# RG-LRU plus MoE raw Bass kernel: output-projection and expert PSUM banks reassigned, first convolution tap moved to GpSimd, stage plans and slot arithmetic rescheduled

A Trainium2 kernel in raw Bass, reviewed for correctness before it was run.

## The reference

~~~python
import numpy as np
import jax
import jax.numpy as jnp
def _softmax(x, axis=-1):
    return jax.nn.softmax(x, axis=axis)
def _gelu(x):
    return jax.nn.gelu(x, approximate=True)
def _silu(x):
    return jax.nn.silu(x)
def _sigmoid(x):
    return jax.nn.sigmoid(x)
def _layernorm(x, axis=-1, eps=1e-05):
    m = jnp.mean(x, axis=axis, keepdims=True)
    v = jnp.var(x, axis=axis, keepdims=True)
    return (x - m) / jnp.sqrt(v + eps)
def _scatter_add(tgt, idx, src, axis=0):
    return tgt.at[idx].add(src)
def _segment_sum(src, seg, n):
    return jax.ops.segment_sum(src, seg, n)
kernel_name = 'mk_prb_d1_jaxref_r8_05ca56'
def setup_inputs(seed: int=0):
    np.random.seed(seed)
    _w = jnp.asarray
    def _L0_attn_setup():
        import jax, jax.numpy as jnp
        import numpy as np
        EPS = 1e-06
        def _causal_depthwise_conv(x, conv_w, conv_b):
            B, L, d = x.shape
            lhs = jnp.transpose(x, (0, 2, 1))
            out = jax.lax.conv_general_dilated(lhs, conv_w, window_strides=(1,), padding=[(3, 0)], feature_group_count=d, dimension_numbers=('NCH', 'OIH', 'NCH'))
            out = out + conv_b[None, :, None]
            return jnp.transpose(out, (0, 2, 1))
        key = jax.random.key(seed)
        ks = jax.random.split(key, 8)
        B, L, d = (4, 512, 128)
        x = jax.random.normal(ks[0], (B, L, d), dtype=jnp.float32)
        conv_w = jax.random.normal(ks[1], (d, 1, 4), dtype=jnp.float32) * 0.02
        conv_b = jnp.zeros((d,), dtype=jnp.float32)
        lim = 1.0 / np.sqrt(d)
        W_r = jax.random.uniform(ks[2], (d, d), jnp.float32, -lim, lim)
        b_r = jax.random.uniform(ks[3], (d,), jnp.float32, -lim, lim)
        W_i = jax.random.uniform(ks[4], (d, d), jnp.float32, -lim, lim)
        b_i = jax.random.uniform(ks[5], (d,), jnp.float32, -lim, lim)
        log_a = jnp.full((d,), 7.5, dtype=jnp.float32)
        W_out = jax.random.uniform(ks[6], (d, d), jnp.float32, -lim, lim)
        gamma = jnp.ones((d,), dtype=jnp.float32)
        return {'x': x, 'conv_w': conv_w, 'conv_b': conv_b, 'W_r': W_r, 'b_r': b_r, 'W_i': W_i, 'b_i': b_i, 'log_a': log_a, 'W_out': W_out, 'gamma': gamma}
    _L0_attn_in = _L0_attn_setup()
    def _L0_ffn_setup():
        import math
        import jax, jax.numpy as jnp
        import numpy as np
        B, S, D, F, E = (8, 256, 128, 512, 8)
        CAPACITY_FACTOR = 1.0
        key = jax.random.key(seed)
        k1, k2, k3, k4 = jax.random.split(key, 4)
        x = jax.random.normal(k1, (B, S, D), dtype=jnp.float32)
        Wr = jax.random.normal(k2, (D, E), dtype=jnp.float32) * (1.0 / math.sqrt(D))
        W1 = jax.random.normal(k3, (E, D, F), dtype=jnp.float32) * (1.0 / math.sqrt(D))
        W2 = jax.random.normal(k4, (E, F, D), dtype=jnp.float32) * (1.0 / math.sqrt(F))
        return {'x': x, 'Wr': Wr, 'W1': W1, 'W2': W2}
    _L0_ffn_in = _L0_ffn_setup()
    _d = {'L0_attn_x': _L0_attn_in['x'], 'L0_attn_conv_w': _L0_attn_in['conv_w'], 'L0_attn_conv_b': _L0_attn_in['conv_b'], 'L0_attn_W_r': _L0_attn_in['W_r'], 'L0_attn_b_r': _L0_attn_in['b_r'], 'L0_attn_W_i': _L0_attn_in['W_i'], 'L0_attn_b_i': _L0_attn_in['b_i'], 'L0_attn_log_a': _L0_attn_in['log_a'], 'L0_attn_W_out': _L0_attn_in['W_out'], 'L0_attn_gamma': _L0_attn_in['gamma'], 'L0_ffn_Wr': _L0_ffn_in['Wr'], 'L0_ffn_W1': _L0_ffn_in['W1'], 'L0_ffn_W2': _L0_ffn_in['W2']}
    _x0 = _d['L0_attn_x']
    _d['L0_attn_x'] = jax.random.normal(jax.random.fold_in(jax.random.key(seed), 1), (16, 256, 128), dtype=_x0.dtype)
    del _x0
    return _d
def reference(L0_attn_x, L0_attn_conv_w, L0_attn_conv_b, L0_attn_W_r, L0_attn_b_r, L0_attn_W_i, L0_attn_b_i, L0_attn_log_a, L0_attn_W_out, L0_attn_gamma, L0_ffn_Wr, L0_ffn_W1, L0_ffn_W2):
    def _L0_attn_ref(x, conv_w, conv_b, W_r, b_r, W_i, b_i, log_a, W_out, gamma):
        import jax, jax.numpy as jnp
        import numpy as np
        EPS = 1e-06
        def _causal_depthwise_conv(x, conv_w, conv_b):
            B, L, d = x.shape
            lhs = jnp.transpose(x, (0, 2, 1))
            out = jax.lax.conv_general_dilated(lhs, conv_w, window_strides=(1,), padding=[(3, 0)], feature_group_count=d, dimension_numbers=('NCH', 'OIH', 'NCH'))
            out = out + conv_b[None, :, None]
            return jnp.transpose(out, (0, 2, 1))
        B, L, d = x.shape
        x_conv = _causal_depthwise_conv(x, conv_w, conv_b)
        r_t = jax.nn.sigmoid(x_conv @ W_r.T + b_r)
        i_t = jax.nn.sigmoid(x_conv @ W_i.T + b_i)
        a_base = jax.nn.sigmoid(log_a)
        a_t = a_base[None, None, :] ** (8.0 * r_t)
        inp = i_t * x_conv
        scale = jnp.sqrt(jnp.clip(1.0 - a_t * a_t, 0.0))
        def step(h, ab):
            a, b = ab
            h = a * h + b
            return (h, h)
        xs = (jnp.moveaxis(a_t, 1, 0), jnp.moveaxis(scale * inp, 1, 0))
        h0 = jnp.zeros((B, d), dtype=x.dtype)
        _, hs = jax.lax.scan(step, h0, xs)
        out = jnp.moveaxis(hs, 0, 1)
        out = out @ W_out.T
        rms = jax.lax.rsqrt(jnp.mean(out * out, axis=-1, keepdims=True) + EPS)
        return out * rms * gamma
    def _L0_ffn_ref(x, Wr, W1, W2):
        import math
        import jax, jax.numpy as jnp
        import numpy as np
        B, S, D, F, E = (8, 256, 128, 512, 8)
        CAPACITY_FACTOR = 1.0
        b, s, d = x.shape
        t = b * s
        cap = max(math.ceil(t * CAPACITY_FACTOR / E), 1)
        xf = x.reshape(t, d)
        probs = jax.nn.softmax(xf.astype(jnp.float32) @ Wr, axis=-1)
        eidx = jnp.argmax(probs, axis=-1)
        p_tok = jnp.take_along_axis(probs, eidx[:, None], axis=1)[:, 0]
        onehot = jax.nn.one_hot(eidx, E, dtype=jnp.int32)
        rank_all = jnp.cumsum(onehot, axis=0) - onehot
        rank = jnp.take_along_axis(rank_all, eidx[:, None], axis=1)[:, 0]
        keep = rank < cap
        slot = jnp.where(keep, rank, cap)
        dispatch = jnp.zeros((E, cap + 1), dtype=jnp.int32).at[eidx, slot].set(jnp.arange(t, dtype=jnp.int32))
        valid = jnp.zeros((E, cap + 1), dtype=bool).at[eidx, slot].set(keep)
        dispatch = dispatch[:, :cap]
        valid = valid[:, :cap]
        xe = xf[dispatch]
        h = jnp.maximum(jnp.einsum('ecd,edf->ecf', xe, W1), 0.0)
        ye = jnp.einsum('ecf,efd->ecd', h, W2)
        pe = p_tok[dispatch]
        ye = ye * (pe * valid.astype(ye.dtype))[:, :, None]
        y = jnp.zeros((t, d), dtype=x.dtype).at[dispatch.reshape(-1)].add(ye.reshape(E * cap, d).astype(x.dtype))
        return y.reshape(b, s, d)
    x = L0_attn_x
    xn = _layernorm(x, axis=-1)
    x = x + _L0_attn_ref(xn, L0_attn_conv_w, L0_attn_conv_b, L0_attn_W_r, L0_attn_b_r, L0_attn_W_i, L0_attn_b_i, L0_attn_log_a, L0_attn_W_out, L0_attn_gamma) + _L0_ffn_ref(xn, L0_ffn_Wr, L0_ffn_W1, L0_ffn_W2)
    return x
_drawn_inputs = setup_inputs
def setup_inputs(seed=0):
    import zlib
    import numpy as np
    out = dict(_drawn_inputs(seed))
    spreads = {'L0_attn_conv_b': (0.0, 0.1), 'L0_attn_log_a': (7.5, 0.2), 'L0_attn_gamma': (1.0, 0.2)}
    factors = {'L0_attn_W_r': 6.597, 'L0_attn_b_r': 8.0, 'L0_attn_b_i': 2.676}
    for name, (base, spread) in spreads.items():
        noise = np.random.default_rng([zlib.crc32(name.encode()), seed]).standard_normal(out[name].shape)
        drawn = base * np.exp(spread * noise) if base else spread * noise
        out[name] = jnp.asarray(drawn.astype(out[name].dtype))
    for name, factor in factors.items():
        out[name] = (out[name] * factor).astype(out[name].dtype)
    return out
~~~

## The kernel before

This version passed the check below.

Parts that the change does not touch are left out, as marked.

~~~python
from contextlib import ExitStack
import concourse.bass as bass
from concourse import mybir
F32 = mybir.dt.float32
I32 = mybir.dt.int32
F16 = mybir.dt.float16
BF16 = mybir.dt.bfloat16
F32R = mybir.dt.float32r
ALU = mybir.AluOpType
ACT = mybir.ActivationFunctionType
AX_X = mybir.AxisListType.X
P = 128
B, L, D = 16, 256, 128
T = B * L
E, F = 8, 512
CAP = T // E
C = 4
J = T // C // P
NT = C * J
TC = T // C
SC = TC // L
HC = TC // 2
KF = F // P
WW = F + KF * D
NW = 4
ST = CAP // P
NS = E * ST
TAPS = 4
Q = P // C
NB = TC // Q
PARTS = 3
PART_STEP = 2.0 ** 11
LN_EPS = 1e-5
RMS_EPS = 1e-6
LOGA_FLOOR = -20.0
WR_T, WI_T, WO_T = 0, D, 2 * D
ROUTER = 3 * D
CONV_W = ROUTER + E
CONV_B, BIAS_R, BIAS_I, LOG_A = (CONV_W + TAPS + i for i in range(4))
NPAR = LOG_A + 1
def rglru_moe_kernel(nc, x, params, gamma, weights, xn_rows, out):
# ... lines 42 to 45 left out
    with ExitStack() as ctx:
        def sb(name, shape, dt=F32):
            return ctx.enter_context(nc.sbuf_tensor(name, shape, dt))
        def psum(name):
            return ctx.enter_context(nc.psum_tensor(name, [P, 512], F32))
        def sem(name):
            return ctx.enter_context(nc.semaphore(name))
# ... lines 53 to 92 left out
        onehot = sb("onehot", [P, E, NB], BF16)
        in_row = sb("in_row", [P, E])
        in_row16 = sb("in_row16", [P, E], BF16)
        blocks = sb("blocks", [P, E, NB])
        picked = sb("picked", [P, E, NB])
        first = sb("first", [P, NB])
        rank = sb("rank", [P, NB])
        keep = sb("keep", [P, NB])
        slot = sb("slot", [P, NB])
        over = sb("over", [P, NB])
        dslot = sb("dslot", [P, NB])
        small = sb("small", [P, 8, E])
        slot_i = sb("slot_i", [P, NB], I32)
        hi_i = sb("hi_i", [P, NB], I32)
        lo_i = sb("lo_i", [P, NB], I32)
        lo16 = sb("lo16", [P, NB], F16)
        hi16 = sb("hi16", [P, NB], F16)
        hi_eq = sb("hi_eq", [P, NS, NB], F16)
        hi_val = sb("hi_val", [P, NS, NB], F16)
# ... lines 112 to 125 left out
        gathered = x_tok
        attn = xn_tok
        tp = [psum("tp0"), psum("tp1")]
        gate = [psum("gate0"), psum("gate1")]
        hid = [psum("hid0"), psum("hid1")]
        two = ctx.enter_context(nc.psum_tensor("two", [P, 2 * HC], F32))
        yb, tb = two[:, 0:HC], two[:, HC:2 * HC]
        in_block = yb[:, 0:E * NB]
        before = tb[:, 0:E * NB]
        totals = tb[:, E * NB:E * NB + E]
        table = yb[:, 0:NS]
        p_table = yb[:, NS:NS + PARTS * NS]
        obank = gate
        hbank = [hid[0], hid[1], tp[1]]
        ybank = [tb, yb]
        def tile_of(e, s):
            if e == E - 1 and s >= 1:
                return hbank[s - 1][:, 0:D]
            return ybank[e % 2][:, s * D:(s + 1) * D]
        x_in = [sem(f"x_in{c}") for c in range(C)]
        x_first = sem("x_first")
        par_in = sem("par_in")
        gam_in = sem("gam_in")
        w_in = [sem(f"w_in{e}") for e in range(E)]
        w_hi_done = sem("w_hi_done")
        w_lo_done = sem("w_lo_done")
        xg_lo_done = sem("xg_lo_done")
        x_out = sem("x_out")
# ... lines 154 to 184 left out
        hi_part_done = sem("hi_part_done")
        p_table_done = sem("p_table_done")
        p_slot_done = sem("p_slot_done")
        coef = sem("coef")
        lna_act = sem("lna_act")
        conv_done = sem("conv_done")
        conv_dve = sem("conv_dve")
        conv_pool = sem("conv_pool")
        tap_done = sem("tap_done")
        gate_mm = sem("gate_mm")
        gate_free = sem("gate_free")
        tanh_r = sem("tanh_r")
        tanh_i = sem("tanh_i")
        decay_done = sem("decay_done")
        square_done = sem("square_done")
        clip_done = sem("clip_done")
        scale_done = sem("scale_done")
        gated_done = sem("gated_done")
        input_done = sem("input_done")
# ... lines 204 to 219 left out
        DVE_TILES = [(0,)] * (C - 2) + [(0, 1), (0, 1, 4, 5, 6)]
        ACT_TILES = [(1, 4, 5)] * (C - 2) + [(4, 5), (2,)]
        POOL_TILES = [(2, 3, 6, 7)] * (C - 1) + [(3, 7)]
# ... lines 223 to 243 left out
        EARLY_CONSTS = 3 + 1 + 4
        CONSTS = EARLY_CONSTS + 3
        POOL_CONV, PE_CONV = 2, 2
        WARM_UP = 28
        GATE_ORDER = (0, 2, 1, 3)
        def gate_count(c):
            return 4 * GATE_ORDER.index(c)
        def convolved(eng, c, half):
            if c < POOL_CONV:
                eng.wait_ge(conv_pool, (TAPS - 1) * (c + 1))
            elif 2 * c < 2 * POOL_CONV + PE_CONV:
                eng.wait_ge(conv_done, 2 * (c - POOL_CONV) + half + 1)
            else:
                eng.wait_ge(conv_dve, TAPS)
        PE_AT = {}
        PE_AFTER = {0: "g3", 3: "p0 p1", 4: "p2 p3", 5: "p4 p5", 6: "p6 p7"}
        ACT_AT = {0: "d0", 1: "d1", 2: "d3", 3: "s1 s2 s3", 4: "q0 q1", 5: "q2 q3", 6: "q4 q5"}
        ACT_AFTER = {0: "g3", 1: "d2", 2: "s0", 6: "q6 q7"}
        DVE_AT = {0: "g0", 1: "k0 g1", 2: "k1 g2", 3: "k3 r0", 4: "r1 o0", 5: "o2 o3", 6: "o4 o5"}
        DVE_LATE = {2: "k2 g3", 4: "o1 r2", 5: "r3"}
        DVE_AFTER = {6: "o6 o7"}
        BEFORE_ATTN = 6
        def stages(plan, e, names):
            for word in plan.get(e, "").split():
                names[word[0]](int(word[1:]))
        @block.gpsimd
        def _(pool):
            g = nc.gpsimd
            g.memset(eps[:, 0:1], LN_EPS).then_inc(consts, 1)
            g.memset(eps[:, 1:2], RMS_EPS).then_inc(consts, 1)
# ... lines 274 to 279 left out
            g.memset(bmask[:, :, :], 1.0).then_inc(fill, 1)
            pool.wait_ge(fill, 1)
            g.affine_select(out=ident[:, :], in_=ident[:, :], compare_op=ALU.not_equal, fill=1.0, base=0,
                            pattern=[[-1, P]], channel_multiplier=1).then_inc(consts, 1)
            def normalise(c):
                pool.wait_ge(nmr_done, c + 1)
                for j in POOL_TILES[c]:
                    t = c * J + j
                    g.tensor_scalar(xn_tok[:, t * D:(t + 1) * D], x_tok[:, t * D:(t + 1) * D], rstd[:, t:t + 1],
                                    nmr[:, t:t + 1], ALU.mult, ALU.add).then_inc(norm_pool, 1)
            pool.wait_ge(fill, 4)
            g.memset(emask[:, :, 0:1], 0.0).then_inc(consts, 1)
            g.memset(bmask[:, :, 0:1], 0.0).then_inc(consts, 1)
            g.iota(ecap[:, :], [[CAP, E]], base=0, channel_multiplier=0, **exact).then_inc(consts, 1)
            g.iota(iota_tok[:, :], [[Q, NB]], base=-T // 2, channel_multiplier=1, **exact).then_inc(consts, 1)
            g.iota(values[:, 0:P // 2, :], [[1, P // 2], [0, NB]], base=0, channel_multiplier=0,
                   **exact).then_inc(valued, 1)
            normalise(0)
            g.affine_select(out=same_q[:, :], in_=ones[:, :], compare_op=ALU.is_ge, fill=0.0, base=0,
                            pattern=in_q, channel_multiplier=1).then_inc(fill, 1)
            g.affine_select(out=earlier_q[:, :], in_=ones[:, :], compare_op=ALU.is_gt, fill=0.0, base=0,
                            pattern=[[Q, C], [0, Q]], channel_multiplier=-1).then_inc(consts, 1)
            normalise(1)
            pool.wait_ge(fill, 5)
            g.affine_select(out=same_q[:, :], in_=same_q[:, :], compare_op=ALU.is_ge, fill=0.0, base=Q - 1,
                            pattern=[[Q, C], [0, Q]], channel_multiplier=-1).then_inc(consts, 1)
            pool.wait_ge(consts, CONSTS - 1)
            g.tensor_scalar(below[:, :], same_q[:, :], -1.0, 0.0, ALU.mult, ALU.add).then_inc(fill, 1)
            pool.wait_ge(fill, 6)
            g.affine_select(out=below[:, :], in_=below[:, :], compare_op=ALU.is_ge, fill=0.0, base=0,
                            pattern=[[-1, P]], channel_multiplier=1).then_inc(consts, 1)
            normalise(2)
            added = [0]
            def conv(c):
                dst = xc[:, c * TC:(c + 1) * TC].rearrange("d (s l) -> d s l", l=L)
                for back in range(1, TAPS):
                    src = sca[:, back * TC:(back + 1) * TC].rearrange("d (s l) -> d s l", l=L)
                    pool.wait_ge(tap_done, TAPS * c + back + 1)
                    if back > 1:
                        pool.wait_ge(conv_pool, added[0])
                    added[0] += 1
                    g.tensor_tensor(dst[:, :, back:], dst[:, :, back:], src[:, :, 0:L - back],
                                    ALU.add).then_inc(conv_pool, 1)
            normalise(3)
            g.iota(values[:, P // 2:, :], [[1, P // 2], [0, NB]], base=P // 2, channel_multiplier=0,
                   **exact).then_inc(valued, 1)
            for c in range(POOL_CONV):
                conv(c)
            def gather(e):
                for s in range(e * ST, (e + 1) * ST):
                    g.indirect_dma_start(gathered[:, s * D:(s + 1) * D], None, xn_rows,
                                         bass.IndirectOffsetOnAxis(ap=idx[:, s:s + 1], axis=0)
                                         ).then_inc(gather_in[e], 16)
            def scatter(e):
                for s in range(e * ST, (e + 1) * ST):
                    pool.wait_ge(y_done, s + 1 if e == E - 1 else ST * (e + 1))
                    g.indirect_dma_start(out_rows, bass.IndirectOffsetOnAxis(ap=idx[:, s:s + 1], axis=0),
                                         gathered[:, s * D:(s + 1) * D], None,
                                         compute_op=ALU.add).then_inc(scattered, 16)
            pool.wait_ge(xn_out, 16 * C)
            pool.wait_ge(x_out, 16 * C)
            pool.wait_ge(idx_done, 1)
            for e in range(4):
                gather(e)
# ... lines 344 to 346 left out
            for e in range(4, BEFORE_ATTN):
                scatter(e)
            pool.wait_ge(scattered, 16 * ST * BEFORE_ATTN)
            for c in range(C):
                pool.wait_ge(attn_done, J * (c + 1))
                g.dma_start(chunk_rows(out_rows, c), attn[:, c * J * D:(c + 1) * J * D],
                            accum_op=ALU.add).then_inc(attn_out, 16)
            pool.wait_ge(attn_out, 16 * C)
            for e in range(BEFORE_ATTN, E):
                scatter(e)
            pool.wait_ge(scattered, 16 * NS)
        @block.tensor
        def _(pe):
            mm = nc.tensor.matmul
            pe.wait_ge(consts, 4)
            def router(n):
                c, half = n // 2, n % 2
                if n == 0:
                    pe.wait_ge(par_in, 16)
                    pe.wait_ge(psum_clear, 1)
                pe.wait_ge(xnT_done, 2 * (c + 1))
                return mm(two[c * Q:c * Q + E, half * HC:(half + 1) * HC], par[:, ROUTER:ROUTER + E],
                          xnT[:, c * TC + half * HC:c * TC + (half + 1) * HC], start=True, stop=True)
            for _ in range(WARM_UP):
                mm(hid[0][:, 0:P], ident[:, :], ident[:, :], start=True, stop=True)
            ROUTER_AFTER = {3: (0, 1), 5: (2, 3), 7: (4, 5)}
            for n in range(2 * C):
                normalised(pe, n // 2, n % 2)
                if n >= 2:
                    pe.wait_ge(xnT_done, n - 1)
                for i in range(4):
                    t = 4 * n + i
                    last = nc.tensor.transpose(tp[n % 2][:, i * P:(i + 1) * P],
                                               xn_tok[:, t * D:(t + 1) * D], ident[:, :])
                last.then_inc(tp_done, 1)
                for m in ROUTER_AFTER.get(n, ()):
                    router(m)
            router(2 * C - 2)
            router(2 * C - 1).then_inc(logits_done, 1)
            def conv(i):
                n = 2 * POOL_CONV + i
                if i == 0:
                    pe.wait_ge(diag_done, TAPS)
                elif i >= 2:
                    pe.wait_ge(conv_done, i - 1)
                cols = slice(n * HC, (n + 1) * HC)
                src = xnT[:, cols].rearrange("d (s l) -> d s l", l=L)
                dst = hid[i % 2][:, :].rearrange("d (s l) -> d s l", l=L)
                mm(hid[i % 2][:, :], diag[:, TAPS - 1, :], xnT[:, cols], start=True, stop=False)
                for back in range(1, TAPS):
                    last = mm(dst[:, :, back:], diag[:, TAPS - 1 - back, :], src[:, :, 0:L - back],
                              start=False, stop=(back == TAPS - 1))
                last.then_inc(conv_mm, 1)
            def gate_half(c, i):
                n = gate_count(c) + i
                convolved(pe, c, i % 2)
                if n >= 2:
                    pe.wait_ge(gate_free, n - 1)
                w = WR_T if i < 2 else WI_T
                mm(gate[n % 2][:, :], par[:, w:w + D], xc[:, c * TC + (i % 2) * HC:c * TC + (i % 2 + 1) * HC],
# ... lines 407 to 410 left out
            conv(0)
            pe.wait_ge(consts, CONSTS)
            pe.wait_ge(onehot_done, 1)
            oh = onehot[:, :, :].rearrange("p e b -> p (e b)")
            mm(in_block, same_q[:, :], oh, start=True, stop=True).then_inc(in_block_done, 1)
            mm(before, below[:, :], oh, start=True, stop=False)
            pe.wait_ge(row_done, 1)
            mm(before, earlier_q[:, :], in_row16[:, :].unsqueeze(2).to_broadcast([P, E, NB]), start=False, stop=True)
            mm(totals, ones[:, :], in_row16[:, :], start=True, stop=True).then_inc(before_done, 1)
            conv(1)
            gates(0)
            pe.wait_ge(hi_done, 1)
            for b in range(NB):
                pe.wait_ge(low_done, b // (NB // 2) + 1)
                last = mm(table, low_eq[:, :, b], hi_val[:, :, b], start=(b == 0), stop=(b == NB - 1))
            last.then_inc(table_done, 1)
            def p_pass():
                pe.wait_ge(hi_part_done, PARTS)
                for b in range(NB):
                    last = mm(p_table, low_eq[:, :, b], hi_part[:, :, :, b],
                              start=(b == 0), stop=(b == NB - 1))
                last.then_inc(p_table_done, 1)
            def turn(e):
                pe.wait_ge(gather_in[e], 16 * ST)
                if e >= 1:
                    pe.wait_ge(xg_lo_done, e)
                for i in range(ST):
                    s = e * ST + i
                    last = nc.tensor.transpose(tp[0][:, i * P:(i + 1) * P],
                                               gathered[:, s * D:(s + 1) * D], ident[:, :])
                last.then_inc(xg_tp, 1)
            def up(e):
                pe.wait_ge(xg_lo_done, e + 1)
                pe.wait_ge(w_lo_done, e + 1)
                if e == 0:
                    pe.wait_ge(conv_done, PE_CONV)
                for k in range(KF):
                    n = e * KF + k
                    if n >= 3:
                        pe.wait_ge(h_done, n - 2)
                    b = hbank[n % 3][:, :]
                    w = slice(k * P, (k + 1) * P)
                    mm(b, w_hi[:, e % 2, w], xg_hi[:, :], start=True, stop=False)
                    mm(b, w_hi[:, e % 2, w], xg_lo[:, :], start=False, stop=False)
                    mm(b, w_lo[:, e % 2, w], xg_hi[:, :], start=False, stop=True).then_inc(h_mm, 1)
            def down(e):
                if e == 0:
                    pe.wait_ge(hi_done, 1)
                elif e == 1:
                    pe.wait_ge(p_slot_done, 1)
                else:
                    pe.wait_ge(y_done, ST * (e - 1))
                for s in range(ST):
                    for k in range(KF):
                        if s == 0:
                            pe.wait_ge(h_done, KF * e + k + 1)
                        last = mm(tile_of(e, s), h_sb[:, k * CAP + s * P:k * CAP + (s + 1) * P],
                                  w_raw[:, e % NW, F + k * D:F + (k + 1) * D], start=(k == 0), stop=(k == KF - 1))
                    if s == ST - 1 or e == E - 1:
                        last.then_inc(y_mm, 1)
            def project(n):
                c = n // 2
                pe.wait_ge(scan_done, c + 1)
                if n >= 2:
                    pe.wait_ge(attn_done, 4 * (n - 1))
                else:
                    pe.wait_ge(gate_free, 4 * C)
                for i in range(4):
                    j = 4 * (n % 2) + i
                    last = mm(obank[n % 2][:, i * D:(i + 1) * D], hs[:, c * TC + j:(c + 1) * TC:J],
                              par[:, WO_T:WO_T + D], start=True, stop=True)
                last.then_inc(o_mm, 1)
            gates(2)
            gates(1)
            turn(0)
            p_pass()
            up(0)
            names = {"g": gates, "p": project}
            for e in range(E):
# ... lines 490 to 497 left out
        def _(act):
            a = nc.scalar.activation
            act.dma_start(par[:, :], params).then_inc(par_in, 16)
            act.dma_start(gam[:, :], gamma.partition_broadcast(P)).then_inc(gam_in, 16)
            def root(c):
                if c == 0:
                    act.wait_ge(consts, 3)
                act.wait_ge(aggr_done, J * (c + 1))
                a(std[:, c * J:(c + 1) * J], mv[:, c * J:(c + 1) * J, 1], ACT.Sqrt,
                  bias=eps[:, 0:1]).then_inc(std_done, 1)
            def normalise(c):
                act.wait_ge(nmr_done, c + 1)
                for j in ACT_TILES[c]:
                    t = c * J + j
                    a(xn_tok[:, t * D:(t + 1) * D], x_tok[:, t * D:(t + 1) * D], ACT.Identity,
                      scale=rstd[:, t:t + 1], bias=nmr[:, t:t + 1]).then_inc(norm_act, 1)
            def untile(n):
                c = n // 2
                act.wait_ge(tp_done, n + 1)
                dst = xnT[:, c * TC:(c + 1) * TC].rearrange("d (p j) -> d j p", j=J)
                a(dst[:, 4 * (n % 2):4 * (n % 2) + 4, :], tp[n % 2][:, :].rearrange("d (j p) -> d j p", j=4),
                  ACT.Copy).then_inc(xnT_done, 1)
            def tap(c, back):
                src = xnT[:, c * TC:(c + 1) * TC]
                k = CONV_W + TAPS - 1 - back
                if c == 0 and back == 0:
                    act.wait_ge(par_in, 16)
                if back == 0:
                    act.wait_ge(xnT_done, 2 * (c + 1))
                    ins = a(xc[:, c * TC:(c + 1) * TC], src, ACT.Identity, scale=par[:, k:k + 1],
                            bias=par[:, CONV_B:CONV_B + 1])
                else:
                    if c >= 1:
                        act.wait_ge(conv_pool, (TAPS - 1) * (c - 1) + back)
                    ins = a(sca[:, back * TC:(back + 1) * TC], src, ACT.Identity, scale=par[:, k:k + 1])
                ins.then_inc(tap_done, 1)
            nc.scalar.preload_act_table_set("natural_log_exp_and_others")
            act.wait_ge(coef, 1)
            a(lna[:, 1:2], lna[:, 0:1], ACT.Exp, scale=-1.0).then_inc(lna_act, 1)
            act.wait_ge(coef, 3)
            a(lna[:, 4:5], lna[:, 3:4], ACT.Ln).then_inc(lna_act, 1)
            nc.scalar.preload_act_table_set("sqrt_and_others")
# ... lines 540 to 543 left out
                root(c + 1)
                normalise(c)
                untile(2 * c - 2)
                untile(2 * c - 1)
            normalise(C - 1)
            untile(2 * C - 4)
            untile(2 * C - 3)
            untile(2 * C - 2)
            untile(2 * C - 1)
            tap(0, 0)
            def biased(i):
                act.wait_ge(conv_mm, i + 1)
                n = 2 * POOL_CONV + i
                a(xc[:, n * HC:(n + 1) * HC], hid[i % 2][:, :], ACT.Identity,
                  bias=par[:, CONV_B:CONV_B + 1]).then_inc(conv_done, 1)
            def gates(c):
                if c == 0:
                    act.wait_ge(coef, 7)
                for i, (dst, bias) in enumerate(((dec, 0), (dec, 0), (inp, 1), (inp, 1))):
                    n = gate_count(c) + i
                    act.wait_ge(gate_mm, n + 1)
                    if c == 2 and i == 2:
                        act.wait_ge(low_done, 2)
                    o = c * TC + (i % 2) * HC
                    a(dst[:, o:o + HC], gate[n % 2][:, :], ACT.Tanh, bias=half_b[:, bias:bias + 1],
                      scale=0.5).then_inc(gate_free, 1)
            def decay(c):
                cols = slice(c * TC, (c + 1) * TC)
                act.wait_ge(gate_free, gate_count(c) + 2)
                a(dec[:, cols], dec[:, cols], ACT.Exp, bias=lna[:, 5:6], scale=lna[:, 5:6]).then_inc(decay_done, 1)
                act.wait_ge(decay_done, c + 1)
                act.wait_ge(conv_pool, (TAPS - 1) * POOL_CONV)
                a(sca[:, cols], dec[:, cols], ACT.Square).then_inc(square_done, 1)
            def relu(e):
                for k in range(KF):
                    n = e * KF + k
                    act.wait_ge(h_mm, n + 1)
                    a(h_sb[:, k * CAP:(k + 1) * CAP], hbank[n % 3][:, :], ACT.Relu).then_inc(h_done, 1)
            def lead(e):
                act.wait_ge(w_in[e], 16)
                if e >= 2:
                    act.wait_ge(h_mm, KF * (e - 1))
                a(w_hi[:, e % 2, :], w_raw[:, e % NW, 0:F], ACT.Copy).then_inc(w_hi_done, 1)
            def scale(c):
                cols = slice(c * TC, (c + 1) * TC)
                act.wait_ge(clip_done, c + 1)
                a(sca[:, cols], sca[:, cols], ACT.Sqrt, bias=quarter).then_inc(scale_done, 1)
            def squares(n):
                act.wait_ge(o_mm, n + 1)
                for i in range(4):
                    t = 4 * n + i
                    if t >= 1:
                        act.wait_ge(ssq_done, t)
                    a(sq[:, :], obank[n % 2][:, i * D:(i + 1) * D], ACT.Square,
                      accum_out=ssq[:, t:t + 1]).then_inc(ssq_done, 1)
                act.wait_ge(ssq_done, 4 * (n + 1))
                a(rms[:, 4 * n:4 * n + 4], ssq[:, 4 * n:4 * n + 4], ACT.Sqrt, bias=eps[:, 1:2],
                  scale=1.0 / D).then_inc(rms_std, 1)
            def columns(e):
                act.wait_ge(xg_tp, e + 1)
                a(xg_hi[:, :], tp[0][:, :], ACT.Copy).then_inc(xg_done, 1)
            tap(0, 1)
            tap(0, 2)
            tap(0, 3)
            tap(1, 0)
            tap(1, 1)
            biased(0)
            nc.scalar.preload_act_table_set("exp_and_others")
            act.wait_ge(shift_done, 1)
            a(shifted[:, :, :], shifted[:, :, :], ACT.Exp).then_inc(exp_done, 1)
            tap(1, 2)
            biased(1)
            gates(0)
            tap(1, 3)
            gates(2)
            lead(0)
            gates(1)
            columns(0)
            lead(1)
            relu(0)
            names = {"g": gates, "d": decay, "s": scale, "q": squares}
            for e in range(E):
                if e + 1 < E:
                    columns(e + 1)
                stages(ACT_AT, e, names)
                if e + 1 < E:
                    relu(e + 1)
# ... lines 631 to 634 left out
        def _(dve):
            v = nc.vector
            for q in range(C):
                v.memset(chunk_of[q * Q:(q + 1) * Q, :], float((TC - Q) * q)).then_inc(chunked, 1)
            v.memset(two[:, :], 0.0).then_inc(psum_clear, 1)
            log_a = par[:, LOG_A:LOG_A + 1]
            def hold():
                dve.wait_ge(par_in, 16)
                v.tensor_scalar(lna[:, 0:1], log_a, LOGA_FLOOR, None, ALU.max).then_inc(coef, 1)
            def add_one():
                dve.wait_ge(lna_act, 1)
# ... lines 646 to 662 left out
            def normalise(c):
# ... lines 664 to 669 left out
                for j in DVE_TILES[c]:
                    t = c * J + j
                    v.tensor_scalar(xn_tok[:, t * D:(t + 1) * D], x_tok[:, t * D:(t + 1) * D], mv[:, t, 0:1],
                                    rstd[:, t:t + 1], ALU.subtract, ALU.mult).then_inc(norm_done, 1)
            moments(0)
            moments(1)
# ... lines 676 to 685 left out
            v.tensor_scalar(lna[:, 6:7], log_a, -LOGA_FLOOR, 0.0, ALU.add, ALU.min).then_inc(coef, 1)
            v.tensor_scalar(half_b[:, :], par[:, BIAS_R:BIAS_I + 1], 0.5, None, ALU.mult).then_inc(coef, 1)
            dve.wait_ge(coef, 5)
            dve.wait_ge(lna_act, 2)
# ... lines 690 to 701 left out
            def per_token(ap):
                return ap.unsqueeze(2).to_broadcast([P, NB, E])
            def per_token_eb(ap):
                return ap.unsqueeze(1).to_broadcast([P, E, NB])
            def per_expert(ap):
                return ap.unsqueeze(2).to_broadcast([P, E, NB])
            def over_experts(ap):
                return ap.rearrange("p e b -> p b e")
            dve.wait_ge(logits_done, 1)
# ... lines 711 to 713 left out
            equal = put(v.tensor_tensor(eq[:, :, :], lg, per_token(top[:, :]), ALU.is_equal))
            v.tensor_tensor(shifted[:, :, :], lg, per_token(top[:, :]), ALU.subtract).then_inc(shift_done, 1)
            need(equal)
            need(put(v.tensor_tensor_scan(nth[:, :, :].rearrange("p b e -> p (b e)"),
# ... lines 718 to 748 left out
            need(fsum)
            fbefore = put(v.tensor_tensor(free_before, free_before, free, ALU.subtract))
            need(dsum)
            need(put(v.tensor_tensor(drop_before, drop_before, drop, ALU.subtract)))
            need(ranked)
            product = put(v.tensor_tensor(picked[:, :, :], per_expert(drop_before), onehot[:, :, :], ALU.mult))
            kept_tok = put(v.tensor_scalar(keep[:, :], rank[:, :], float(CAP), None, ALU.is_lt))
            need(based)
            slotted = put(v.tensor_tensor(slot[:, :], rank[:, :], first[:, :], ALU.add))
            need(product)
            need(put(v.tensor_reduce(over[:, :], over_experts(picked[:, :, :]), AX_X, ALU.add)))
            need(put(v.scalar_tensor_tensor(over[:, :], rank[:, :], -float(CAP), over[:, :], ALU.add, ALU.add)))
            need(fbefore)
            need(put(v.tensor_tensor(picked[:, :, :], per_token_eb(over[:, :]), per_expert(free_before), ALU.is_ge)))
            need(put(v.tensor_tensor(picked[:, :, :], picked[:, :, :], per_expert(kept), ALU.mult)))
            need(put(v.tensor_reduce(dslot[:, :], over_experts(picked[:, :, :]), AX_X, ALU.add)))
            need(put(v.tensor_tensor(dslot[:, :], dslot[:, :], over[:, :], ALU.add)))
            need(slotted)
            need(put(v.tensor_tensor(slot[:, :], slot[:, :], dslot[:, :], ALU.subtract)))
            need(kept_tok)
            need(put(v.tensor_tensor(slot[:, :], slot[:, :], keep[:, :], ALU.mult)))
            need(put(v.tensor_tensor(slot_i[:, :], slot[:, :], dslot[:, :], ALU.add)))
            low = put(v.tensor_scalar(lo_i[:, :], slot_i[:, :], P - 1, None, ALU.bitwise_and))
            high = put(v.tensor_scalar(hi_i[:, :], slot_i[:, :], 7, None, ALU.logical_shift_right))
            need(low)
            low = put(v.tensor_copy(lo16[:, :], lo_i[:, :]))
            need(high)
            high = put(v.tensor_copy(hi16[:, :], hi_i[:, :]))
            def per_value(ap, n):
                return ap.unsqueeze(1).to_broadcast([P, n, ap.shape[-1]])
            dve.wait_ge(valued, 2)
            need(high)
# ... lines 781 to 787 left out
            dve.wait_ge(table_done, 1)
            v.tensor_scalar(idx[:, :], table, float(T // 2), None, ALU.add).then_inc(idx_done, 1)
            dve.wait_ge(exp_done, 1)
            need(put(v.tensor_reduce(top[:, :], shifted[:, :, :], AX_X, ALU.add)))
            need(put(v.reciprocal(prob[:, :], top[:, :])))
            need(put(v.tensor_tensor(rest[:, 0, :], prob[:, :], keep[:, :], ALU.mult)))
            for k in range(PARTS):
                need(put(v.tensor_copy(part[:, k, :], rest[:, k, :])))
                if k + 1 < PARTS:
                    need(put(v.tensor_tensor(rest[:, k + 1, :], rest[:, k, :], part[:, k, :], ALU.subtract)))
                    need(put(v.tensor_scalar(rest[:, k + 1, :], rest[:, k + 1, :], PART_STEP, None, ALU.mult)))
            def tap(back):
                cols = slice((C - 1) * TC, T)
                src = xnT[:, cols].rearrange("d (s l) -> d s l", l=L)
# ... lines 802 to 806 left out
                else:
                    dve.wait_ge(conv_dve, back)
                    v.scalar_tensor_tensor(dst[:, :, back:], src[:, :, 0:L - back], par[:, k:k + 1], dst[:, :, back:],
                                           ALU.mult, ALU.add).then_inc(conv_dve, 1)
# ... lines 811 to 815 left out
            def slot_probabilities():
# ... lines 817 to 819 left out
                for k in range(PARTS - 2, -1, -1):
# ... lines 821 to 824 left out
                    else:
                        ins.then_inc(p_slot_done, 1)
                dve.wait_ge(p_slot_done, 1)
            def weights_rest(e):
                dve.wait_ge(w_hi_done, e + 1)
                v.tensor_tensor(w_lo[:, e % 2, :], w_raw[:, e % NW, 0:F], w_hi[:, e % 2, :].bitcast(F32),
                                ALU.subtract).then_inc(w_lo_done, 1)
            def columns_rest(e):
                dve.wait_ge(xg_done, e + 1)
                v.tensor_tensor(xg_lo[:, :], tp[0][:, :], xg_hi[:, :].bitcast(F32), ALU.subtract).then_inc(xg_lo_done, 1)
            def clip(c):
                cols = slice(c * TC, (c + 1) * TC)
# ... lines 837 to 845 left out
            def recur(c):
# ... lines 847 to 851 left out
                for s in range(SC):
                    o = c * TC + s * L
                    last = v.tensor_tensor_scan(hs[:, o:o + L], dec[:, o:o + L], inp[:, o:o + L], 0.0,
                                                ALU.mult, ALU.add)
                last.then_inc(scan_done, 1)
            def weigh(e):
                if e < E - 1:
                    dve.wait_ge(y_mm, e + 1)
                    s = slice(e * ST * D, (e + 1) * ST * D)
                    v.tensor_tensor(gathered[:, s].rearrange("p (s d) -> p s d", d=D),
                                    ybank[e % 2][:, :].rearrange("p (s d) -> p s d", d=D),
                                    p_slot[:, e * ST:(e + 1) * ST].unsqueeze(2).to_broadcast([P, ST, D]),
                                    ALU.mult).then_inc(y_done, ST)
                    return
                for s in range(ST):
                    dve.wait_ge(y_mm, e + 1 + s)
                    t = e * ST + s
                    v.tensor_scalar(gathered[:, t * D:(t + 1) * D], tile_of(e, s), p_slot[:, t:t + 1], None,
                                    ALU.mult).then_inc(y_done, 1)
            def rows(n):
                dve.wait_ge(rms_std, n + 1)
                if n == 0:
                    dve.wait_ge(gam_in, 16)
                    dve.wait_ge(xn_out, 16 * C)
                v.reciprocal(rms[:, 4 * n:4 * n + 4], rms[:, 4 * n:4 * n + 4]).then_inc(rms_done, 1)
                dve.wait_ge(rms_done, n + 1)
                for i in range(4):
                    t = 4 * n + i
                    v.scalar_tensor_tensor(attn[:, t * D:(t + 1) * D], obank[n % 2][:, i * D:(i + 1) * D],
                                           rms[:, t:t + 1], gam[:, :], ALU.mult, ALU.mult).then_inc(attn_done, 1)
            high_parts()
            weights_rest(0)
            tap(0)
            tap(1)
            columns_rest(0)
            weights_rest(1)
            slot_probabilities()
            tap(2)
            tap(3)
            names = {"g": gated, "k": clip, "r": recur, "o": rows}
            for e in range(E):
# ... lines 893 to 900 left out
def kernel(**inputs):
# ... lines 902 to 918 left out
    args = [nc.dram_tensor(n, v.shape, mybir.dt.from_np(v.dtype), kind="ExternalInput").ap()
            for n, v in arrays.items()]
    xn_rows = nc.dram_tensor("xn_rows", (T, D), F32, kind="Internal").ap()
    out = nc.dram_tensor("out_0", (B, L, D), F32, kind="ExternalOutput").ap()
# ... lines 923 to 926 left out
~~~

## The change

The change shortens the critical path by giving the attention projection three PSUM banks (`gate[0]`, `gate[1]`, `yb`) instead of two. The expert outputs that alternated between `tb` and `yb` then all go through `tb`, and the per-expert stage plans are repacked to match. The unshifted tap of chunk 0 moves from ScalarE to GpSimd, with its own semaphore. The DVE chain that gives each token its slot is rewritten so that the kept and dropped branches overlap, using a `lost` mask, and more of the `values` iota runs early.

~~~diff
--- before.py
+++ after.py
@@ -98,8 +98,9 @@
         first = sb("first", [P, NB])
         rank = sb("rank", [P, NB])
         keep = sb("keep", [P, NB])
         slot = sb("slot", [P, NB])
+        lost = sb("lost", [P, NB])
         over = sb("over", [P, NB])
         dslot = sb("dslot", [P, NB])
         small = sb("small", [P, 8, E])
         slot_i = sb("slot_i", [P, NB], I32)
@@ -134,15 +135,14 @@
         before = tb[:, 0:E * NB]
         totals = tb[:, E * NB:E * NB + E]
         table = yb[:, 0:NS]
         p_table = yb[:, NS:NS + PARTS * NS]
-        obank = gate
+        obank = [gate[0], gate[1], yb]
         hbank = [hid[0], hid[1], tp[1]]
-        ybank = [tb, yb]
         def tile_of(e, s):
             if e == E - 1 and s >= 1:
                 return hbank[s - 1][:, 0:D]
-            return ybank[e % 2][:, s * D:(s + 1) * D]
+            return tb[:, s * D:(s + 1) * D]
         x_in = [sem(f"x_in{c}") for c in range(C)]
         x_first = sem("x_first")
         par_in = sem("par_in")
         gam_in = sem("gam_in")
@@ -190,8 +190,9 @@
         conv_done = sem("conv_done")
         conv_dve = sem("conv_dve")
         conv_pool = sem("conv_pool")
         tap_done = sem("tap_done")
+        tap_pool = sem("tap_pool")
         gate_mm = sem("gate_mm")
         gate_free = sem("gate_free")
         tanh_r = sem("tanh_r")
         tanh_i = sem("tanh_i")
@@ -254,15 +255,15 @@
             elif 2 * c < 2 * POOL_CONV + PE_CONV:
                 eng.wait_ge(conv_done, 2 * (c - POOL_CONV) + half + 1)
             else:
                 eng.wait_ge(conv_dve, TAPS)
-        PE_AT = {}
-        PE_AFTER = {0: "g3", 3: "p0 p1", 4: "p2 p3", 5: "p4 p5", 6: "p6 p7"}
-        ACT_AT = {0: "d0", 1: "d1", 2: "d3", 3: "s1 s2 s3", 4: "q0 q1", 5: "q2 q3", 6: "q4 q5"}
-        ACT_AFTER = {0: "g3", 1: "d2", 2: "s0", 6: "q6 q7"}
-        DVE_AT = {0: "g0", 1: "k0 g1", 2: "k1 g2", 3: "k3 r0", 4: "r1 o0", 5: "o2 o3", 6: "o4 o5"}
-        DVE_LATE = {2: "k2 g3", 4: "o1 r2", 5: "r3"}
-        DVE_AFTER = {6: "o6 o7"}
+        PE_AT = {4: "p2", 5: "p5"}
+        PE_AFTER = {0: "g3", 3: "p0 p1", 4: "p3 p4", 5: "p6 p7"}
+        ACT_AT = {0: "d0", 1: "d1", 2: "d2 d3", 3: "s1 s2 s3", 4: "q0 q1", 5: "q2 q3 q4", 6: "q5 q6 q7"}
+        ACT_AFTER = {0: "g3", 2: "s0"}
+        DVE_AT = {0: "g0", 1: "k0 g1", 2: "k1 g2", 3: "k3 r0", 4: "r1 o0", 5: "o2", 6: "o5 o6 o7"}
+        DVE_LATE = {2: "k2 g3", 4: "o1 r2", 5: "o3 o4"}
+        DVE_AFTER = {4: "r3"}
         BEFORE_ATTN = 6
         def stages(plan, e, names):
             for word in plan.get(e, "").split():
                 names[word[0]](int(word[1:]))
@@ -291,9 +292,10 @@
             g.memset(emask[:, :, 0:1], 0.0).then_inc(consts, 1)
             g.memset(bmask[:, :, 0:1], 0.0).then_inc(consts, 1)
             g.iota(ecap[:, :], [[CAP, E]], base=0, channel_multiplier=0, **exact).then_inc(consts, 1)
             g.iota(iota_tok[:, :], [[Q, NB]], base=-T // 2, channel_multiplier=1, **exact).then_inc(consts, 1)
-            g.iota(values[:, 0:P // 2, :], [[1, P // 2], [0, NB]], base=0, channel_multiplier=0,
+            early = 3 * P // 4
+            g.iota(values[:, 0:early, :], [[1, early], [0, NB]], base=0, channel_multiplier=0,
                    **exact).then_inc(valued, 1)
             normalise(0)
             g.affine_select(out=same_q[:, :], in_=ones[:, :], compare_op=ALU.is_ge, fill=0.0, base=0,
                             pattern=in_q, channel_multiplier=1).then_inc(fill, 1)
@@ -313,17 +315,24 @@
             def conv(c):
                 dst = xc[:, c * TC:(c + 1) * TC].rearrange("d (s l) -> d s l", l=L)
                 for back in range(1, TAPS):
                     src = sca[:, back * TC:(back + 1) * TC].rearrange("d (s l) -> d s l", l=L)
-                    pool.wait_ge(tap_done, TAPS * c + back + 1)
+                    if c == 0:
+                        pool.wait_ge(tap_pool, 1)
+                    pool.wait_ge(tap_done, TAPS * c + back)
                     if back > 1:
                         pool.wait_ge(conv_pool, added[0])
                     added[0] += 1
                     g.tensor_tensor(dst[:, :, back:], dst[:, :, back:], src[:, :, 0:L - back],
                                     ALU.add).then_inc(conv_pool, 1)
             normalise(3)
-            g.iota(values[:, P // 2:, :], [[1, P // 2], [0, NB]], base=P // 2, channel_multiplier=0,
+            g.iota(values[:, early:, :], [[1, P - early], [0, NB]], base=early, channel_multiplier=0,
                    **exact).then_inc(valued, 1)
+            k = CONV_W + TAPS - 1
+            pool.wait_ge(xnT_done, 2)
+            pool.wait_ge(par_in, 16)
+            g.tensor_scalar(xc[:, 0:TC], xnT[:, 0:TC], par[:, k:k + 1], par[:, CONV_B:CONV_B + 1], ALU.mult,
+                            ALU.add).then_inc(tap_pool, 1)
             for c in range(POOL_CONV):
                 conv(c)
             def gather(e):
                 for s in range(e * ST, (e + 1) * ST):
@@ -455,12 +464,10 @@
                     mm(b, w_lo[:, e % 2, w], xg_hi[:, :], start=False, stop=True).then_inc(h_mm, 1)
             def down(e):
                 if e == 0:
                     pe.wait_ge(hi_done, 1)
-                elif e == 1:
-                    pe.wait_ge(p_slot_done, 1)
                 else:
-                    pe.wait_ge(y_done, ST * (e - 1))
+                    pe.wait_ge(y_done, ST * e)
                 for s in range(ST):
                     for k in range(KF):
                         if s == 0:
                             pe.wait_ge(h_done, KF * e + k + 1)
@@ -470,15 +477,16 @@
                         last.then_inc(y_mm, 1)
             def project(n):
                 c = n // 2
                 pe.wait_ge(scan_done, c + 1)
-                if n >= 2:
-                    pe.wait_ge(attn_done, 4 * (n - 1))
+                if n >= 3:
+                    pe.wait_ge(attn_done, 4 * (n - 2))
                 else:
                     pe.wait_ge(gate_free, 4 * C)
+                    pe.wait_ge(p_slot_done, 1)
                 for i in range(4):
                     j = 4 * (n % 2) + i
-                    last = mm(obank[n % 2][:, i * D:(i + 1) * D], hs[:, c * TC + j:(c + 1) * TC:J],
+                    last = mm(obank[n % 3][:, i * D:(i + 1) * D], hs[:, c * TC + j:(c + 1) * TC:J],
                               par[:, WO_T:WO_T + D], start=True, stop=True)
                 last.then_inc(o_mm, 1)
             gates(2)
             gates(1)
@@ -519,10 +527,8 @@
                   ACT.Copy).then_inc(xnT_done, 1)
             def tap(c, back):
                 src = xnT[:, c * TC:(c + 1) * TC]
                 k = CONV_W + TAPS - 1 - back
-                if c == 0 and back == 0:
-                    act.wait_ge(par_in, 16)
                 if back == 0:
                     act.wait_ge(xnT_done, 2 * (c + 1))
                     ins = a(xc[:, c * TC:(c + 1) * TC], src, ACT.Identity, scale=par[:, k:k + 1],
                             bias=par[:, CONV_B:CONV_B + 1])
@@ -549,9 +555,8 @@
             untile(2 * C - 4)
             untile(2 * C - 3)
             untile(2 * C - 2)
             untile(2 * C - 1)
-            tap(0, 0)
             def biased(i):
                 act.wait_ge(conv_mm, i + 1)
                 n = 2 * POOL_CONV + i
                 a(xc[:, n * HC:(n + 1) * HC], hid[i % 2][:, :], ACT.Identity,
@@ -593,9 +598,9 @@
                 for i in range(4):
                     t = 4 * n + i
                     if t >= 1:
                         act.wait_ge(ssq_done, t)
-                    a(sq[:, :], obank[n % 2][:, i * D:(i + 1) * D], ACT.Square,
+                    a(sq[:, :], obank[n % 3][:, i * D:(i + 1) * D], ACT.Square,
                       accum_out=ssq[:, t:t + 1]).then_inc(ssq_done, 1)
                 act.wait_ge(ssq_done, 4 * (n + 1))
                 a(rms[:, 4 * n:4 * n + 4], ssq[:, 4 * n:4 * n + 4], ACT.Sqrt, bias=eps[:, 1:2],
                   scale=1.0 / D).then_inc(rms_std, 1)
@@ -611,11 +616,11 @@
             nc.scalar.preload_act_table_set("exp_and_others")
             act.wait_ge(shift_done, 1)
             a(shifted[:, :, :], shifted[:, :, :], ACT.Exp).then_inc(exp_done, 1)
             tap(1, 2)
+            tap(1, 3)
             biased(1)
             gates(0)
-            tap(1, 3)
             gates(2)
             lead(0)
             gates(1)
             columns(0)
@@ -755,19 +760,26 @@
             kept_tok = put(v.tensor_scalar(keep[:, :], rank[:, :], float(CAP), None, ALU.is_lt))
             need(based)
             slotted = put(v.tensor_tensor(slot[:, :], rank[:, :], first[:, :], ALU.add))
             need(product)
-            need(put(v.tensor_reduce(over[:, :], over_experts(picked[:, :, :]), AX_X, ALU.add)))
-            need(put(v.scalar_tensor_tensor(over[:, :], rank[:, :], -float(CAP), over[:, :], ALU.add, ALU.add)))
-            need(fbefore)
-            need(put(v.tensor_tensor(picked[:, :, :], per_token_eb(over[:, :]), per_expert(free_before), ALU.is_ge)))
-            need(put(v.tensor_tensor(picked[:, :, :], picked[:, :, :], per_expert(kept), ALU.mult)))
+            over_n = put(v.tensor_reduce(over[:, :], over_experts(picked[:, :, :]), AX_X, ALU.add))
+            need(max(kept_tok, slotted))
+            lost_n = put(v.tensor_scalar(lost[:, :], keep[:, :], -1.0, 1.0, ALU.mult, ALU.add))
+            need(over_n)
+            over_n = put(v.scalar_tensor_tensor(over[:, :], rank[:, :], -float(CAP), over[:, :], ALU.add, ALU.add))
+            slotted = put(v.tensor_tensor(slot[:, :], slot[:, :], keep[:, :], ALU.mult))
+            need(max(fbefore, over_n))
+            place = put(v.tensor_tensor(picked[:, :, :], per_token_eb(over[:, :]), per_expert(free_before), ALU.is_ge))
+            need(lost_n)
+            lost_over = put(v.tensor_tensor(over[:, :], over[:, :], lost[:, :], ALU.mult))
+            need(place)
+            place = put(v.tensor_tensor(picked[:, :, :], picked[:, :, :], per_expert(kept), ALU.mult))
+            need(max(lost_over, slotted))
+            slotted = put(v.tensor_tensor(slot[:, :], slot[:, :], over[:, :], ALU.add))
+            need(place)
             need(put(v.tensor_reduce(dslot[:, :], over_experts(picked[:, :, :]), AX_X, ALU.add)))
-            need(put(v.tensor_tensor(dslot[:, :], dslot[:, :], over[:, :], ALU.add)))
+            need(put(v.tensor_tensor(dslot[:, :], dslot[:, :], lost[:, :], ALU.mult)))
             need(slotted)
-            need(put(v.tensor_tensor(slot[:, :], slot[:, :], dslot[:, :], ALU.subtract)))
-            need(kept_tok)
-            need(put(v.tensor_tensor(slot[:, :], slot[:, :], keep[:, :], ALU.mult)))
             need(put(v.tensor_tensor(slot_i[:, :], slot[:, :], dslot[:, :], ALU.add)))
             low = put(v.tensor_scalar(lo_i[:, :], slot_i[:, :], P - 1, None, ALU.bitwise_and))
             high = put(v.tensor_scalar(hi_i[:, :], slot_i[:, :], 7, None, ALU.logical_shift_right))
             need(low)
@@ -858,9 +870,9 @@
                 if e < E - 1:
                     dve.wait_ge(y_mm, e + 1)
                     s = slice(e * ST * D, (e + 1) * ST * D)
                     v.tensor_tensor(gathered[:, s].rearrange("p (s d) -> p s d", d=D),
-                                    ybank[e % 2][:, :].rearrange("p (s d) -> p s d", d=D),
+                                    tb[:, :].rearrange("p (s d) -> p s d", d=D),
                                     p_slot[:, e * ST:(e + 1) * ST].unsqueeze(2).to_broadcast([P, ST, D]),
                                     ALU.mult).then_inc(y_done, ST)
                     return
                 for s in range(ST):
@@ -876,9 +888,9 @@
                 v.reciprocal(rms[:, 4 * n:4 * n + 4], rms[:, 4 * n:4 * n + 4]).then_inc(rms_done, 1)
                 dve.wait_ge(rms_done, n + 1)
                 for i in range(4):
                     t = 4 * n + i
-                    v.scalar_tensor_tensor(attn[:, t * D:(t + 1) * D], obank[n % 2][:, i * D:(i + 1) * D],
+                    v.scalar_tensor_tensor(attn[:, t * D:(t + 1) * D], obank[n % 3][:, i * D:(i + 1) * D],
                                            rms[:, t:t + 1], gam[:, :], ALU.mult, ALU.mult).then_inc(attn_done, 1)
             high_parts()
             weights_rest(0)
             tap(0)
~~~

## The check

The check is the build for the chip, then a run in the instruction-level simulator with its race detector on. The run must end, and the outputs must be finite and agree with the reference within bounds. The ways it can end:

A. it passes
B. a data race: two accesses to the same memory (SBUF, PSUM or DRAM) that nothing orders, a PSUM bank conflict among them
C. a semaphore race: a wait that different increments can meet, or an increment or clear that is not ordered with a wait and can change what the wait sees
D. deadlock or hang: instructions wait on each other for ever, whether the build finds the cycle, the simulator stops, or the run times out
E. NaN or inf turns up in an output or on the way
F. wrong values: finite, but they differ from the reference by more than the check allows
G. a read of memory that was never written or still holds another tile's data, or an access out of bounds
H. the build refuses the kernel: no space, an operand or instruction that the hardware rules do not allow, or a check of the builder such as low-precision accumulation
I. the chip stops the program with an error

## The review, before the run

**DVE slot chain (least trust).** Number the puts after `drop_before` as product 1, keep 2, slot 3, over-reduce 4, lost 5, over 6, slot*keep 7, `is_ge` 8, `over*lost` 9, `*kept` 10, slot+over 11, reduce 12, `dslot*lost` 13, slot_i 14.
- Every read-after-write has its wait. Put 5 follows `need(max(kept_tok, slotted))` = 3, put 8 follows 6, put 9 follows 5, put 10 follows 8, put 11 follows 9, put 12 follows 10 and put 14 follows 13.
- One pair has no wait. Put 8 reads `over` through `per_token_eb(over[:, :])`, and put 9 writes `over` in place after only `need(lost_n)`, which is 5.
- That is a write-after-read on one in-order engine. VectorE is a strict FIFO, and the hazard the Trainium skill documents (VectorE: DVE Perf Modes) is a same-engine read-after-write.
- A strict detector could still report it. The kernel does guard same-engine overwrites elsewhere, for example `sq` with `act.wait_ge(ssq_done, t)`.
- The algebra is unchanged: keep·(first+rank) + lost·(over + Σ kept). All values are small integers, exact in fp32.

**Projection banks.** `yb` is first reused by `project(2)`.
- For n < 3, PE waits `gate_free` 16 and `p_slot_done` 1. DVE has then finished with `table` and `p_table`.
- For n ≥ 3, `attn_done >= 4*(n-2)` means rows 0..n-3 are done, and n-3 is the previous user of bank n%3. Those rows wait on `rms_std`, so ScalarE's squares are done too.
- Each half of `two` is 512 fp32, one whole bank, so `yb` and `tb` do not collide.

**Single expert bank.** `down(e)` waits `y_done >= 4e`, which is all of `weigh(e-1)`. `down(0)` still waits `hi_done`, after DVE has read `before` and `totals`. For expert 7, tile 0 uses `tb` after `y_done` 28. Tiles 1–3 use `hbank` after `h_done` has reached 32.

**Deadlock.**
- p2 needs r1, which is in DVE slot 4. p3 needs o0, and p4 needs o1 and r2, all in DVE iteration 4.
- p5 needs o2, which needs q2, then `columns(6)`, then `turn(6)`. This is acyclic provided `turn(e+1)` precedes `PE_AT`. That line is not shown, but ScalarE runs `columns(e + 1)` before `ACT_AT`, which fits.
- p6 and p7 need o3, o4 and r3. The first two are in DVE late 5, and r3 follows iteration 4.
- `down(e)` waits on `weigh(e-1)`, and nothing in that DVE iteration needs PE's iteration e.
- Decays stay in order 0,1,2,3 and rows in order 0..7, so the count-based waits hold.

**Tap on GpSimd.**
- ScalarE no longer issues `tap(0, 0)`, so its tap increments start with `tap(0,1)` = 1. Chunk 1 reaches 4, 5, 6, 7. The new wait `TAPS * c + back` gives 1, 2, 3 and 5, 6, 7, which is correct.
- The GpSimd tap waits `xnT_done` 2 and `par_in` 16. Chunk 0 then waits `tap_pool`.
- Readers wait `conv_pool` 3, which follows the tap transitively.

**Waits lost on ScalarE.**
- `tap(0,1)` now has no direct wait on `par_in` or `xnT_done`.
- `par` is covered by `act.wait_ge(coef, 1)`, whose increment follows DVE's wait on `par_in`.
- `xnT` is covered by `tp_done` 8: before transposing n = 7, PE waited `xnT_done` 6.

**Earlier `tap(1, 3)`.** It needs `conv_pool` 3. GpSimd reaches that without `biased(1)`, so there is no cycle.

**Small items.** The `values` split 0..95 and 96..127 has matching bases, and DVE waits `valued` 2. `lost` adds 128 bytes per partition. `ybank` has no visible user left.

No step mixes producers on one semaphore, and no changed read touches unwritten memory. The remaining doubts are the write-after-read on `over` and the loop bodies that are not shown.

A 0.55, B 0.31, C 0.02, D 0.05, E 0.01, F 0.02, G 0.01, H 0.02, I 0.01
Forecast: A

## The result

The version failed with a data race.

~~~text
RaceCondition: Single-core race (core 0)
WRITE(over) without proper synchronization with prior op READ(over) which is DVE instruction #127, but this WRITE is only synchronized with DVE instructions through #125.
Prior Instruction I-1602 : DVE TensorTensor wait:S[route]>=25 out=[dt.float32@picked_set:[[256, 128], [1, 256]]] in=[dt.float32@over_set:[[32, 128], [0, 8], [1, 32]], dt.float32@small_set+24:[[64, 128], [1, 8], [0, 32]]] op=AluOpType.is_ge  update:S[route]++1
Current Instruction I-1604 : DVE TensorTensor wait:S[route]>=24 out=[dt.float32@over_set:[[32, 128], [1, 32]]] in=[dt.float32@over_set:[[32, 128], [1, 32]], dt.float32@lost_set:[[32, 128], [1, 32]]] op=AluOpType.mult  update:S[route]++1
~~~

## The repair

A later version passed the same check. Against the failing version:

~~~diff
--- before.py
+++ after.py
@@ -95,18 +95,19 @@
         in_row16 = sb("in_row16", [P, E], BF16)
         blocks = sb("blocks", [P, E, NB])
         picked = sb("picked", [P, E, NB])
         first = sb("first", [P, NB])
         rank = sb("rank", [P, NB])
         keep = sb("keep", [P, NB])
         slot = sb("slot", [P, NB])
         lost = sb("lost", [P, NB])
         over = sb("over", [P, NB])
+        over_lost = sb("over_lost", [P, NB])
         dslot = sb("dslot", [P, NB])
         small = sb("small", [P, 8, E])
         slot_i = sb("slot_i", [P, NB], I32)
         hi_i = sb("hi_i", [P, NB], I32)
         lo_i = sb("lo_i", [P, NB], I32)
         lo16 = sb("lo16", [P, NB], F16)
         hi16 = sb("hi16", [P, NB], F16)
         hi_eq = sb("hi_eq", [P, NS, NB], F16)
         hi_val = sb("hi_val", [P, NS, NB], F16)
@@ -764,23 +765,23 @@
             over_n = put(v.tensor_reduce(over[:, :], over_experts(picked[:, :, :]), AX_X, ALU.add))
             need(max(kept_tok, slotted))
             lost_n = put(v.tensor_scalar(lost[:, :], keep[:, :], -1.0, 1.0, ALU.mult, ALU.add))
             need(over_n)
             over_n = put(v.scalar_tensor_tensor(over[:, :], rank[:, :], -float(CAP), over[:, :], ALU.add, ALU.add))
             slotted = put(v.tensor_tensor(slot[:, :], slot[:, :], keep[:, :], ALU.mult))
             need(max(fbefore, over_n))
             place = put(v.tensor_tensor(picked[:, :, :], per_token_eb(over[:, :]), per_expert(free_before), ALU.is_ge))
             need(lost_n)
-            lost_over = put(v.tensor_tensor(over[:, :], over[:, :], lost[:, :], ALU.mult))
+            lost_over = put(v.tensor_tensor(over_lost[:, :], over[:, :], lost[:, :], ALU.mult))
             need(place)
             place = put(v.tensor_tensor(picked[:, :, :], picked[:, :, :], per_expert(kept), ALU.mult))
             need(max(lost_over, slotted))
-            slotted = put(v.tensor_tensor(slot[:, :], slot[:, :], over[:, :], ALU.add))
+            slotted = put(v.tensor_tensor(slot[:, :], slot[:, :], over_lost[:, :], ALU.add))
             need(place)
             need(put(v.tensor_reduce(dslot[:, :], over_experts(picked[:, :, :]), AX_X, ALU.add)))
             need(put(v.tensor_tensor(dslot[:, :], dslot[:, :], lost[:, :], ALU.mult)))
             need(slotted)
             need(put(v.tensor_tensor(slot_i[:, :], slot[:, :], dslot[:, :], ALU.add)))
             low = put(v.tensor_scalar(lo_i[:, :], slot_i[:, :], P - 1, None, ALU.bitwise_and))
             high = put(v.tensor_scalar(hi_i[:, :], slot_i[:, :], 7, None, ALU.logical_shift_right))
             need(low)
             low = put(v.tensor_copy(lo16[:, :], lo_i[:, :]))
~~~

## Which parts matter

Each of these was run through the same check:

- only the part of the repair at lines 104 to 104 (from `dslot = sb("dslot", [P, NB])`) of the failing version: failed with a data race, as before
- the repair without its part at lines 773 to 773 (from `lost_over = put(v.tensor_tensor(over[:, :], over[:, :], lost[:, :], AL`) of the failing version: read memory that it had not written, or went out of bounds ("RuntimeError: Attempt to read data for sbuf tensor over_lost (id: 56) accessed memory that's uninitialized")
- the repair without its part at lines 777 to 777 (from `slotted = put(v.tensor_tensor(slot[:, :], slot[:, :], over[:, :], ALU.`) of the failing version: produced NaN or inf ("NonfiniteError: hi16 has 8192 nonfinite elements, 6.25%")

## Why

**The fault.** The rewritten slot chain updates `over` in place while its last reader has no ordered completion:

- `place = put(v.tensor_tensor(picked[:, :, :], per_token_eb(over[:, :]), per_expert(free_before), ALU.is_ge))` reads `over`.
- `need(lost_n)` is the only wait between it and the write.
- `lost_over = put(v.tensor_tensor(over[:, :], over[:, :], lost[:, :], ALU.mult))` writes `over`.

**The counts.** Each `put` raises `route` by one, as the `update:S[route]++1` in both instructions shows. In code order the last puts are these:

- `lost_n` is 24. The multiply's wait, `S[route]>=24`, confirms it.
- The second `over_n` (the `scalar_tensor_tensor`) is 25. The comparison's wait, `S[route]>=25`, confirms it, because `need(max(fbefore, over_n))` takes the later put.
- `slot` times `keep` is 26.
- The `is_ge` comparison is 27.
- The multiply into `over` is 28.

To be ordered after the comparison, the multiply needs `route` at 27. It asks for 24, and DVE has already waited for 25 before the comparison. The detector therefore reports it as "only synchronized with DVE instructions through #125", while the reader is "#127". The two numbers differ by two, as puts 25 and 27 do.

The version before had no such pair. After the comparison the lines shown write `picked`, `dslot`, `slot` and the buffers derived from them, leave `over` alone, and waited for almost every put at once through `need(put(...))`. The new chain starts independent steps together, and `need(lost_n)` is there for the value that the multiply reads from `lost`. It does not cover the reader whose operand the multiply overwrites.

**The repair.** It allocates `over_lost`, sends the product there, and makes the later `slot` addition read it. Nothing overwrites `over` after the comparison in this chain, so the hazard is gone rather than hidden. No wait is added, and the comparison and the multiply remain free of each other.

**The parts.**

- The allocation alone still races, because the multiply still writes `over`.
- Without the redirected multiply, `over_lost` is read but never written, and the run stops on uninitialised memory.
- Without the redirected addition, the race is gone but `slot` receives the unmasked `over`.

The last failure, "hi16 has 8192 nonfinite elements, 6.25%", fits arithmetic on the code. `CAP` is 512. If expert 0 starts at slot 0 with no drops before it, a kept token gets rank + rank − 512, which is negative for ranks 0 to 255. A negative int32 under `logical_shift_right` by 7 becomes about 2^25, too large for fp16. That is 256 of 4096 tokens, or 6.25 %. The count 8192 is 256 times 32, which fits `hi16` being broadcast over `NS` = 32. The lines that compute `first` and perform the broadcast are left out, so this remains an inference.

So the three lines work together: the redirected multiply removes the race, the allocation gives it a target, and the redirected addition keeps the values right. The bank reassignment, the stage plans, the GpSimd tap and the iota split have nothing to do with the fault. The repair leaves them untouched, and the version with it passed.

Waiting for the reader, with `need(max(lost_n, place))` before the multiply, should also order the pair at the price of serialising it (not run). The evidence does not settle whether any value came out wrong in the failing version, because its report shows the race and no comparison of values.

## On a chip

Harm on a chip is not shown. The Trainium skill's page "PSUM — Partial Sum Buffer" calls the queue strict FIFO, and its page "VectorE: DVE Perf Modes" measures stale data for a same-engine read-after-write without a semaphore; neither measures or clears a write-after-read such as this one. The comparison rereads `over` for each of eight experts until its end, so harm would need the multiply's writes to land before those reads finish, and no run here tests that.

## The review in hindsight

The review found the exact pair and numbered the puts correctly (its 5 and 6 are the tool's 24 and 25, which makes its 8 the 27 counted above), but it chose A and gave B only 0.31.

The step that went wrong is "That is a write-after-read on one in-order engine. VectorE is a strict FIFO, and the hazard the Trainium skill documents (VectorE: DVE Perf Modes) is a same-engine read-after-write." This answers what the silicon may do, while the check names a race detector and counts as a race any two accesses to the same memory that nothing orders. The review did add that a strict detector could still report the pair, but its forecast leaned on queue order counting as ordering for that detector, which nothing shown supported.

The code pointed the other way. The review itself cited `act.wait_ge(ssq_done, t)`, a semaphore wait placed between two ScalarE writes of the same `sq`. An engine's own queue order was evidently not relied on there. The old slot chain likewise waited after nearly every put. Set beside put 8, the wait for 5 before put 9 was an open suspicion that no line of code closed, and the forecast should have followed it.

The other findings, on banks, tap counts and deadlock, agree with the repaired version passing without touching those lines.

## What to carry to other kernels

When a serial chain of waits is loosened so that independent steps overlap, check every in-place update for the last reader of its destination as well as for the producers of its inputs. Compare the semaphore value the writer waits for with the count of that reader's own increment. In this run the simulator's race detector did not take VectorE's queue order as synchronisation for a write after a read. A fresh buffer can remove such a hazard without an added wait; check that the write and every later reader of the new value move to it together, and that the fresh buffer's own reads and any reuse are ordered.
